# Conditional projection rebuilt as block-diagonal full-array matmuls in two rounds, with the PSUM evacuation and per-tile engine order reworked

A Trainium2 kernel in raw Bass, reviewed for correctness before it was run.

## The reference

~~~python
import numpy as np
import jax
import jax.numpy as jnp
def _softmax(x, axis=-1):
    return jax.nn.softmax(x, axis=axis)
def _gelu(x):
    return jax.nn.gelu(x, approximate=True)
def _silu(x):
    return jax.nn.silu(x)
def _sigmoid(x):
    return jax.nn.sigmoid(x)
def _layernorm(x, axis=-1, eps=1e-05):
    m = jnp.mean(x, axis=axis, keepdims=True)
    v = jnp.var(x, axis=axis, keepdims=True)
    return (x - m) / jnp.sqrt(v + eps)
def _scatter_add(tgt, idx, src, axis=0):
    return tgt.at[idx].add(src)
def _segment_sum(src, seg, n):
    return jax.ops.segment_sum(src, seg, n)
kernel_name = 'mk_adaln_ffn_d1_seqx_r4_3c47a5'
def setup_inputs(seed: int=0):
    np.random.seed(seed)
    _w = jnp.asarray
    def _rec_inputs():
        import jax
        import jax.numpy as jnp
        _rk = jax.random.key(seed)
        x = -7.109e-05 + 0.9999 * jax.random.normal(jax.random.fold_in(_rk, 1), (64, 64, 1024), jnp.float32)
        _lenS = 64 - jax.random.randint(jax.random.fold_in(_rk, 7), (64,), 0, max(1, 64 // 4) + 1, jnp.int32)
        _lenS2 = 64 - jax.random.randint(jax.random.fold_in(_rk, 8), (64,), 0, max(1, 64 // 4) + 1, jnp.int32)
        itok_B_0_15 = jax.random.randint(jax.random.fold_in(_rk, 11), (64,), 0, 16, jnp.int32)
        return (x, itok_B_0_15)
    x, itok_B_0_15 = _rec_inputs()
    def _L0_cond_setup():
        import jax, jax.numpy as jnp
        import numpy as np
        NUM_CONDITIONS = 16
        IN_CH = 64
        OUT_CH = 64
        B = 64
        T = 1024
        key = jax.random.key(seed)
        k_x, k_w, k_c = jax.random.split(key, 3)
        x = jax.random.normal(k_x, (B, IN_CH, T), dtype=jnp.float32)
        bound = float(np.sqrt(6.0 / IN_CH))
        weights = jax.random.uniform(k_w, (NUM_CONDITIONS, IN_CH, OUT_CH), dtype=jnp.float32, minval=-bound, maxval=bound)
        condition = jax.random.randint(k_c, (B,), 0, NUM_CONDITIONS, dtype=jnp.int64)
        return {'x': x, 'weights': weights, 'condition': condition}
    _L0_cond_all = _L0_cond_setup()
    _L0_cond_in = {k: v for k, v in _L0_cond_all.items() if k in ('weights',)}
    del _L0_cond_all
    def _L0_ffn_setup():
        import jax, jax.numpy as jnp
        import numpy as np
        import math
        B, S, IN, OUT = (4, 512, 1024, 1024)
        E, R, K = (8, 64, 128)
        SCALE = 64.0 / 64.0
        MULTIPLIER = 1.0
        key = jax.random.key(seed)
        ks = jax.random.split(key, 6)
        return {'x': jax.random.normal(ks[0], (B, S, IN), jnp.float32), 'W_org': jax.random.normal(ks[1], (OUT, IN), jnp.float32) * 0.02, 'lora_down': jax.random.normal(ks[2], (E, IN, R), jnp.float32) * 0.02, 'lora_up': jax.random.normal(ks[3], (E, R, OUT), jnp.float32) * 0.02, 'lora_keys': jax.random.normal(ks[4], (E, K), jnp.float32), 'Wq': jax.random.normal(ks[5], (K, IN), jnp.float32) * 0.02}
    _L0_ffn_all = _L0_ffn_setup()
    _L0_ffn_in = {k: v for k, v in _L0_ffn_all.items() if k in ('W_org', 'lora_down', 'lora_up', 'lora_keys', 'Wq')}
    del _L0_ffn_all
    return {'x': x, 'itok_B_0_15': itok_B_0_15, 'L0_cond_weights': _L0_cond_in['weights'], 'L0_ffn_W_org': _L0_ffn_in['W_org'], 'L0_ffn_lora_down': _L0_ffn_in['lora_down'], 'L0_ffn_lora_up': _L0_ffn_in['lora_up'], 'L0_ffn_lora_keys': _L0_ffn_in['lora_keys'], 'L0_ffn_Wq': _L0_ffn_in['Wq']}
def reference(x, itok_B_0_15, L0_cond_weights, L0_ffn_W_org, L0_ffn_lora_down, L0_ffn_lora_up, L0_ffn_lora_keys, L0_ffn_Wq):
    import jax
    import jax.numpy as jnp
    def _L0_cond_ref(x, weights, condition):
        import jax, jax.numpy as jnp
        import numpy as np
        NUM_CONDITIONS = 16
        IN_CH = 64
        OUT_CH = 64
        B = 64
        T = 1024
        W = weights[condition]
        return jnp.einsum('bct,bcd->bdt', x, W)
    def _L0_ffn_ref(x, W_org, lora_down, lora_up, lora_keys, Wq):
        import jax, jax.numpy as jnp
        import numpy as np
        import math
        B, S, IN, OUT = (4, 512, 1024, 1024)
        E, R, K = (8, 64, 128)
        SCALE = 64.0 / 64.0
        MULTIPLIER = 1.0
        base = jnp.einsum('bsi,oi->bso', x, W_org)
        q = jnp.einsum('bi,ki->bk', x.mean(axis=1), Wq)
        scores = jnp.einsum('bk,ek->be', q, lora_keys) / math.sqrt(K)
        coeffs = jax.nn.softmax(scores, axis=-1)
        h = jnp.einsum('bsi,eir->bser', x, lora_down)
        delta = jnp.einsum('be,bser,ero->bso', coeffs, h, lora_up)
        return base + delta * (SCALE * MULTIPLIER)
    x = x + _L0_ffn_ref(_L0_cond_ref(x, L0_cond_weights, itok_B_0_15), L0_ffn_W_org, L0_ffn_lora_down, L0_ffn_lora_up, L0_ffn_lora_keys, L0_ffn_Wq)
    return x
_drawn_inputs = setup_inputs
def setup_inputs(seed=0):
    import zlib
    import numpy as np
    out = dict(_drawn_inputs(seed))
    spreads = {}
    factors = {'L0_ffn_lora_keys': 8.0, 'L0_ffn_Wq': 8.0}
    for name, (base, spread) in spreads.items():
        noise = np.random.default_rng([zlib.crc32(name.encode()), seed]).standard_normal(out[name].shape)
        drawn = base * np.exp(spread * noise) if base else spread * noise
        out[name] = jnp.asarray(drawn.astype(out[name].dtype))
    for name, factor in factors.items():
        out[name] = (out[name] * factor).astype(out[name].dtype)
    return out
~~~

## The kernel before

This version passed the check below.

~~~python
from contextlib import ExitStack
import concourse.bass as bass
from concourse import mybir
P = 128
F32 = mybir.dt.float32
F32R = mybir.dt.float32r
I32 = mybir.dt.int32
ALU = mybir.AluOpType
ACT = mybir.ActivationFunctionType
AX = mybir.AxisListType
def adaln_ffn(
    nc: bass.Bass,
    x: bass.AP,
    cond: bass.AP,
    cond_w: bass.AP,
    w_org: bass.AP,
    lora_down: bass.AP,
    lora_up: bass.AP,
    lora_keys: bass.AP,
    wq: bass.AP,
    out: bass.AP,
):
    B, C, IN = x.shape
    NCOND = cond_w.shape[0]
    OUT = w_org.shape[0]
    E, _, R = lora_down.shape
    K = wq.shape[0]
    ER = E * R
    BT = P // C
    T = B // BT
    KC = IN // P
    EC = ER // P
    OC = OUT // P
    BANK = 512
    NH = OUT // BANK
    HK = KC // 2
    assert BT == 2 and NH == 2 and ER == BANK and KC * C == BANK and K == P and T % 2 == 0
    x_v = x.rearrange("(t b) c s -> t (b c) s", b=BT)
    out_v = out.rearrange("(t b) c s -> t (b c) s", b=BT)
    cond_v = cond.rearrange("(a b) -> a b", a=1)
    down_v = lora_down.rearrange("e (k p) r -> k p e r", p=P)
    up_v = lora_up.rearrange("(m a) r o -> m (a r) o", m=EC)
    org_v = w_org.rearrange("(c p) i -> c p i", p=P)
    DP = KC * ER // IN
    pieces = [("down", n) for n in range(DP)] + [("wq", 0)]
    pieces += [("org", n) for n in range(OC)] + [("up", n) for n in range(EC)]
    place = {piece: n for n, piece in enumerate(pieces)}
    RING = 5
    with ExitStack() as ctx:
        def sb(name, shape, dt=F32):
            return ctx.enter_context(nc.sbuf_tensor(name, shape, dt))
        def psum(name, shape):
            return ctx.enter_context(nc.psum_tensor(name, shape, F32))
        def sem(name):
            return ctx.enter_context(nc.semaphore(name))
        org_t = [sb(f"org_t_{s}", [P, KC, OUT], F32R) for s in "hl"]
        down = [sb(f"down_{s}", [P, KC, ER], F32R) for s in "hl"]
        up = [sb(f"up_{s}", [P, EC, OUT], F32R) for s in "hl"]
        gate = sb("gate", [P, E, KC])
        stage = sb("stage", [P, RING, IN])
        cond_sb = sb("cond_sb", [1, B], I32)
        x_sb = sb("x_sb", [P, 2, IN])
        cw_sb = sb("cw_sb", [P, 2, C])
        xs = [sb(f"x_{s}", [P, IN], F32R) for s in "hl"]
        cws = [sb(f"cw_{s}", [P, C], F32R) for s in "hl"]
        y = [sb(f"y_{s}", [P, 2, KC, P], F32R) for s in "hl"]
        g_sb = sb("g_sb", [P, ER])
        gt = [sb(f"gt_{s}", [P, EC, P], F32R) for s in "hl"]
        out_sb = sb("out_sb", [P, 2, OUT])
        ysum = sb("ysum", [P, BT, KC])
        yg = sb("yg", [P, BT, E, KC])
        z = sb("z", [P, BT, E])
        smax = sb("smax", [P, BT])
        sdiff = sb("sdiff", [P, BT, E])
        sexp = sb("sexp", [P, BT, E])
        ssum = sb("ssum", [P, BT])
        srec = sb("srec", [P, BT])
        coef = sb("coef", [P, E])
        ident = sb("ident", [P, P])
        ones = sb("ones", [P, P])
        keys_sb = sb("keys_sb", [E, K])
        keys_t = sb("keys_t", [K, E])
        y_ps = psum("y_ps", [P, BT, BANK])
        h_ps = psum("h_ps", [P, ER])
        gt_ps = psum("gt_ps", [P, BANK])
        o_ps = psum("o_ps", [P, NH, BANK])
        s_ps = psum("s_ps", [P, BANK])
        t_ps = psum("t_ps", [P, BANK])
        scores = s_ps[:, 0:BT * E].rearrange("p (b e) -> p b e", b=BT)
        keys_ps = s_ps[:, 64:64 + E]
        gate_ps = s_ps[:, 128:128 + KC * E].rearrange("p (k e) -> p k e", e=E)
        turn_ps = [gt_ps, t_ps]
        cond_loaded = sem("cond_loaded")
        keys_loaded = sem("keys_loaded")
        piece_loaded = [sem(f"piece_loaded_{n}") for n in range(len(pieces))]
        tile_loaded = [sem(f"tile_loaded_{p}") for p in range(2)]
        stored = [sem(f"stored_{p}") for p in range(2)]
        ident_zero = sem("ident_zero")
        ident_ready = sem("ident_ready")
        ones_ready = sem("ones_ready")
        keys_turned = sem("keys_turned")
        keys_ready = sem("keys_ready")
        gate_done = sem("gate_done")
        gate_ready = sem("gate_ready")
        org_turned = sem("org_turned")
        org_hi = sem("org_hi")
        org_lo = sem("org_lo")
        down_hi = sem("down_hi")
        down_lo = sem("down_lo")
        up_hi = sem("up_hi")
        up_lo = sem("up_lo")
        x_hi = sem("x_hi")
        x_lo = sem("x_lo")
        y_done = sem("y_done")
        y_hi = sem("y_hi")
        y_lo = sem("y_lo")
        y_summed = sem("y_summed")
        yg_ready = sem("yg_ready")
        z_ready = sem("z_ready")
        scores_done = sem("scores_done")
        smax_ready = sem("smax_ready")
        sdiff_ready = sem("sdiff_ready")
        sexp_ready = sem("sexp_ready")
        ssum_ready = sem("ssum_ready")
        srec_ready = sem("srec_ready")
        coef_ready = sem("coef_ready")
        h_done = sem("h_done")
        g_ready = sem("g_ready")
        g_turned = sem("g_turned")
        gt_hi = sem("gt_hi")
        gt_lo = sem("gt_lo")
        o_done = sem("o_done")
        out_ready = sem("out_ready")
        block = ctx.enter_context(nc.Block())
        @block.sync
        def _(sp):
            def load_tile(t, p):
                sp.dma_start(x_sb[:, p, :], x_v[t, :, :]).then_inc(tile_loaded[p], 16)
                for b in range(BT):
                    which = sp.value_load(cond_sb[0:1, bass.ds(BT * t + b, 1)], min_val=0, max_val=NCOND - 1)
                    sp.dma_start(cw_sb[b * C:(b + 1) * C, p, :], cond_w[which, :, :]).then_inc(tile_loaded[p], 16)
            def load_piece(kind, n):
                at = place[kind, n]
                slot = stage[:, at % RING, :]
                if at >= RING:
                    was, m = pieces[at - RING]
                    if was == "down":
                        sp.wait_ge(down_lo, m + 1)
                    elif was == "wq":
                        sp.wait_ge(gate_done, 1)
                    elif was == "org":
                        sp.wait_ge(org_turned, 2 * (m + 1))
                    else:
                        sp.wait_ge(up_lo, m + 1)
                if kind == "down":
                    for j in range(IN // ER):
                        sp.dma_start(slot[:, j * ER:(j + 1) * ER].rearrange("p (e r) -> p e r", e=E),
                                     down_v[n * (IN // ER) + j]).then_inc(piece_loaded[at], 16)
                elif kind == "wq":
                    sp.dma_start(slot, wq).then_inc(piece_loaded[at], 16)
                elif kind == "org":
                    sp.dma_start(slot, org_v[n]).then_inc(piece_loaded[at], 16)
                else:
                    sp.dma_start(slot, up_v[n]).then_inc(piece_loaded[at], 16)
            def tile(t, p, last=False):
                if not last:
                    sp.wait_ge(out_ready, 2 * t)
                    load_tile(t + 1, 1 - p)
                for h in range(NH):
                    sp.wait_ge(out_ready, 2 * t + h + 1)
                    sp.dma_start(out_v[t, :, h * BANK:(h + 1) * BANK],
                                 out_sb[:, p, h * BANK:(h + 1) * BANK]).then_inc(stored[p], 16)
            sp.dma_start(cond_sb[:, :], cond_v).then_inc(cond_loaded, 16)
            sp.wait_ge(cond_loaded, 16)
            load_tile(0, 0)
            for kind, n in pieces:
                load_piece(kind, n)
            tile(0, 0)
            with sp.Fori(0, T // 2 - 1) as i:
                for u in range(2):
                    tile(2 * i + (1 + u), (1 + u) % 2)
            tile(T - 1, 1, last=True)
            for p in range(2):
                sp.wait_ge(stored[p], 16 * NH * (T // 2))
        @block.gpsimd
        def _(pool):
            pool.memset(ident[:, :], 0.0).then_inc(ident_zero, 1)
            pool.memset(ones[:, :], 1.0).then_inc(ones_ready, 1)
            pool.wait_ge(ident_zero, 1)
            pool.affine_select(out=ident[:, :], in_=ident[:, :], compare_op=ALU.not_equal, fill=1.0,
                               base=0, pattern=[[-1, P]], channel_multiplier=1).then_inc(ident_ready, 1)
        @block.scalar
        def _(act):
            act.dma_start(keys_sb[:, :], lora_keys).then_inc(keys_loaded, 16)
            def split_x(t, p, n):
                act.wait_ge(tile_loaded[p], 48 * (n + 1))
                nc.scalar.activation(cws[0][:, :], cw_sb[:, p, :], ACT.Copy).then_inc(x_hi, 1)
                nc.scalar.activation(xs[0][:, :], x_sb[:, p, :], ACT.Copy).then_inc(x_hi, 1)
            def split_y(t, p):
                act.wait_ge(y_done, t + 1)
                for b in range(BT):
                    nc.scalar.activation(y[0][:, p, :, b * C:(b + 1) * C],
                                         y_ps[:, b, :].rearrange("p (k d) -> p k d", k=KC),
                                         ACT.Copy).then_inc(y_hi, 1)
            def exps(t):
                act.wait_ge(sdiff_ready, t + 1)
                nc.scalar.activation(sexp[:, :, :], sdiff[:, :, :], ACT.Exp,
                                     scale=1.0 / (C * float(K) ** 0.5)).then_inc(sexp_ready, 1)
            def split_g(t):
                act.wait_ge(g_turned, t + 1)
                nc.scalar.activation(gt[0][:, :, :], gt_ps[:, :].rearrange("p (m n) -> p m n", m=EC),
                                     ACT.Copy).then_inc(gt_hi, 1)
            def tile(t, p, n, last=False):
                if not last:
                    split_x(t + 1, 1 - p, n)
                split_g(t)
                if not last:
                    split_y(t + 1, 1 - p)
                    exps(t + 1)
            split_x(0, 0, 0)
            for n in range(DP):
                if n == 1:
                    split_y(0, 0)
                at = place["down", n]
                act.wait_ge(piece_loaded[at], 16 * (IN // ER))
                nc.scalar.activation(down[0][:, 2 * n:2 * n + 2, :],
                                     stage[:, at % RING, :].rearrange("p (k n) -> p k n", n=ER),
                                     ACT.Copy).then_inc(down_hi, 1)
            exps(0)
            for n in range(OC):
                for j in range(2):
                    act.wait_ge(org_turned, 2 * n + j + 1)
                    nc.scalar.activation(org_t[0][:, j * HK:(j + 1) * HK, n * P:(n + 1) * P],
                                         turn_ps[j][:, :].rearrange("p (k n) -> p k n", k=HK),
                                         ACT.Copy).then_inc(org_hi, 1)
            for n in range(EC):
                at = place["up", n]
                act.wait_ge(piece_loaded[at], 16)
                nc.scalar.activation(up[0][:, n, :], stage[:, at % RING, :], ACT.Copy).then_inc(up_hi, 1)
            tile(0, 0, 0)
            with act.Fori(0, T // 2 - 1) as i:
                for u in range(2):
                    tile(2 * i + (1 + u), (1 + u) % 2, i + 1)
            tile(T - 1, 1, T // 2 - 1, last=True)
        @block.vector
        def _(dve):
            def split_x(t, p, n):
                dve.wait_ge(tile_loaded[p], 48 * (n + 1))
                dve.wait_ge(x_hi, 2 * t + 1)
                nc.vector.tensor_tensor(cws[1][:, :], cw_sb[:, p, :], cws[0][:, :], ALU.subtract).then_inc(x_lo, 1)
                dve.wait_ge(x_hi, 2 * t + 2)
                nc.vector.tensor_tensor(xs[1][:, :], x_sb[:, p, :], xs[0][:, :], ALU.subtract).then_inc(x_lo, 1)
            def split_y(t, p):
                for b in range(BT):
                    src = y_ps[:, b, :].rearrange("p (k d) -> p k d", k=KC)
                    dve.wait_ge(y_hi, 2 * t + b + 1)
                    nc.vector.tensor_tensor(y[1][:, p, :, b * C:(b + 1) * C], src,
                                            y[0][:, p, :, b * C:(b + 1) * C], ALU.subtract).then_inc(y_lo, 1)
                    nc.vector.tensor_reduce(ysum[:, b, :], src, AX.X, ALU.add).then_inc(y_summed, 1)
            def gate_sums(t):
                dve.wait_ge(y_summed, 2 * t + 2)
                nc.vector.tensor_tensor(yg[:, :, :, :],
                                        ysum[:, :, :].unsqueeze(2).to_broadcast([P, BT, E, KC]),
                                        gate[:, :, :].unsqueeze(1).to_broadcast([P, BT, E, KC]),
                                        ALU.mult).then_inc(yg_ready, 1)
                dve.wait_ge(yg_ready, t + 1)
                nc.vector.tensor_reduce(z[:, :, :], yg[:, :, :, :], AX.X, ALU.add).then_inc(z_ready, 1)
            def softmax(t):
                dve.wait_ge(scores_done, t + 1)
                nc.vector.tensor_reduce(smax[:, :], scores, AX.X, ALU.max).then_inc(smax_ready, 1)
                dve.wait_ge(smax_ready, t + 1)
                nc.vector.tensor_tensor(sdiff[:, :, :], scores,
                                        smax[:, :].unsqueeze(2).to_broadcast([P, BT, E]),
                                        ALU.subtract).then_inc(sdiff_ready, 1)
                dve.wait_ge(sexp_ready, t + 1)
                nc.vector.tensor_reduce(ssum[:, :], sexp[:, :, :], AX.X, ALU.add).then_inc(ssum_ready, 1)
                dve.wait_ge(ssum_ready, t + 1)
                nc.vector.reciprocal(srec[:, :], ssum[:, :]).then_inc(srec_ready, 1)
                dve.wait_ge(srec_ready, t + 1)
                for b in range(BT):
                    rows = slice(b * C, (b + 1) * C)
                    nc.vector.tensor_scalar(coef[rows, :], sexp[rows, b, :], srec[rows, b:b + 1], None,
                                            ALU.mult).then_inc(coef_ready, 1)
            def scale_h(t):
                dve.wait_ge(coef_ready, 2 * t + 2)
                dve.wait_ge(h_done, t + 1)
                nc.vector.tensor_tensor(g_sb[:, :].rearrange("p (e r) -> p e r", e=E),
                                        h_ps[:, :].rearrange("p (e r) -> p e r", e=E),
                                        coef[:, :].unsqueeze(2).to_broadcast([P, E, R]),
                                        ALU.mult).then_inc(g_ready, 1)
            def split_g(t):
                dve.wait_ge(gt_hi, t + 1)
                nc.vector.tensor_tensor(gt[1][:, :, :], gt_ps[:, :].rearrange("p (m n) -> p m n", m=EC),
                                        gt[0][:, :, :], ALU.subtract).then_inc(gt_lo, 1)
            def add_x(t, p, h):
                cols = slice(h * BANK, (h + 1) * BANK)
                dve.wait_ge(o_done, 2 * t + h + 1)
                nc.vector.tensor_tensor(out_sb[:, p, cols], o_ps[:, h, :], x_sb[:, p, cols],
                                        ALU.add).then_inc(out_ready, 1)
            def tile(t, p, n, last=False, free=None):
                scale_h(t)
                if not last:
                    split_x(t + 1, 1 - p, n)
                split_g(t)
                if free is not None:
                    dve.wait_ge(stored[p], 16 * NH * free)
                add_x(t, p, 0)
                if not last:
                    split_y(t + 1, 1 - p)
                    gate_sums(t + 1)
                    softmax(t + 1)
                add_x(t, p, 1)
            split_x(0, 0, 0)
            for n in range(DP):
                if n == 1:
                    split_y(0, 0)
                at = place["down", n]
                dve.wait_ge(piece_loaded[at], 16 * (IN // ER))
                dve.wait_ge(down_hi, n + 1)
                nc.vector.tensor_tensor(down[1][:, 2 * n:2 * n + 2, :],
                                        stage[:, at % RING, :].rearrange("p (k n) -> p k n", n=ER),
                                        down[0][:, 2 * n:2 * n + 2, :], ALU.subtract).then_inc(down_lo, 1)
            dve.wait_ge(keys_turned, 1)
            nc.vector.tensor_copy(keys_t[:, :], keys_ps).then_inc(keys_ready, 1)
            dve.wait_ge(gate_done, 1)
            nc.vector.tensor_copy(gate[:, :, :].rearrange("p e k -> p k e"), gate_ps).then_inc(gate_ready, 1)
            dve.wait_ge(gate_ready, 1)
            gate_sums(0)
            softmax(0)
            for n in range(OC):
                for j in range(2):
                    dve.wait_ge(org_hi, 2 * n + j + 1)
                    dst = slice(j * HK, (j + 1) * HK), slice(n * P, (n + 1) * P)
                    nc.vector.tensor_tensor(org_t[1][:, dst[0], dst[1]],
                                            turn_ps[j][:, :].rearrange("p (k n) -> p k n", k=HK),
                                            org_t[0][:, dst[0], dst[1]], ALU.subtract).then_inc(org_lo, 1)
            for n in range(EC):
                at = place["up", n]
                dve.wait_ge(piece_loaded[at], 16)
                dve.wait_ge(up_hi, n + 1)
                nc.vector.tensor_tensor(up[1][:, n, :], stage[:, at % RING, :], up[0][:, n, :],
                                        ALU.subtract).then_inc(up_lo, 1)
            tile(0, 0, 0)
            tile(1, 1, 1)
            with dve.Fori(0, T // 2 - 1 - 1) as i:
                for u in range(2):
                    tile(2 * i + (2 + u), u, i + 1 + u, free=i + 1)
            tile(T - 2, 0, T // 2 - 1, free=T // 2 - 1)
            tile(T - 1, 1, T // 2, last=True, free=T // 2 - 1)
        @block.tensor
        def _(pe):
            PASSES = ((0, 0), (1, 0), (0, 1))
            def make_y(t):
                pe.wait_ge(x_hi, 2 * t + 2)
                pe.wait_ge(x_lo, 2 * t + 2)
                for k in range(KC):
                    for q, (s, m) in enumerate(PASSES):
                        for b in range(BT):
                            rows = slice(b * C, (b + 1) * C)
                            mm = nc.tensor.matmul(y_ps[:, b, k * C:(k + 1) * C],
                                                  xs[s][rows, k * P:(k + 1) * P], cws[m][rows, :],
                                                  start=(q == 0), stop=(q == len(PASSES) - 1))
                mm.then_inc(y_done, 1)
            def make_h(t, p, first=False):
                pe.wait_ge(y_hi, 2 * t + 2)
                pe.wait_ge(y_lo, 2 * t + 2)
                for k in range(KC):
                    if first and k % 2 == 0:
                        pe.wait_ge(down_lo, k // 2 + 1)
                    for q, (s, m) in enumerate(PASSES):
                        mm = nc.tensor.matmul(h_ps[:, :], y[s][:, p, k, :], down[m][:, k, :],
                                              start=(k == 0 and q == 0), stop=(k == KC - 1 and q == 2))
                mm.then_inc(h_done, 1)
            def base(t, p, h, ks):
                for k in ks:
                    for q, (s, m) in enumerate(PASSES):
                        nc.tensor.matmul(o_ps[:, h, :], y[s][:, p, k, :],
                                         org_t[m][:, k, h * BANK:(h + 1) * BANK],
                                         start=(k == 0 and q == 0), stop=False)
            def turn_g(t):
                pe.wait_ge(g_ready, t + 1)
                for m in range(EC):
                    mm = nc.tensor.transpose(gt_ps[:, m * P:(m + 1) * P], g_sb[:, m * P:(m + 1) * P], ident[:, :])
                mm.then_inc(g_turned, 1)
            def add_lora(t, h):
                pe.wait_ge(gt_hi, t + 1)
                pe.wait_ge(gt_lo, t + 1)
                for e in range(EC):
                    for q, (s, m) in enumerate(PASSES):
                        mm = nc.tensor.matmul(o_ps[:, h, :], gt[s][:, e, :],
                                              up[m][:, e, h * BANK:(h + 1) * BANK],
                                              start=False, stop=(e == EC - 1 and q == 2))
                mm.then_inc(o_done, 1)
            def make_scores(t):
                pe.wait_ge(z_ready, t + 1)
                nc.tensor.matmul(s_ps[:, 0:BT * E], ones[:, :], z[:, :, :].rearrange("p b e -> p (b e)"),
                                 start=True, stop=True).then_inc(scores_done, 1)
            def tile(t, p, last=False):
                make_h(t, p)
                rest(t, p, last)
            def rest(t, p, last=False):
                pe.wait_ge(out_ready, 2 * t)
                base(t, p, 0, range(HK))
                turn_g(t)
                base(t, p, 0, range(HK, KC))
                add_lora(t, 0)
                if not last:
                    pe.wait_ge(y_summed, 2 * t + 2)
                    make_y(t + 1)
                base(t, p, 1, range(KC))
                if not last:
                    make_scores(t + 1)
                add_lora(t, 1)
            pe.wait_ge(ident_ready, 1)
            pe.wait_ge(keys_loaded, 16)
            nc.tensor.transpose(keys_ps, keys_sb[:, :], ident[0:E, 0:E]).then_inc(keys_turned, 1)
            make_y(0)
            make_h(0, 0, first=True)
            pe.wait_ge(keys_ready, 1)
            at = place["wq", 0]
            pe.wait_ge(piece_loaded[at], 16)
            for k in range(KC):
                mm = nc.tensor.matmul(gate_ps[:, k, :], stage[:, at % RING, k * P:(k + 1) * P], keys_t[:, :],
                                      start=True, stop=True)
            mm.then_inc(gate_done, 1)
            pe.wait_ge(ones_ready, 1)
            pe.wait_ge(gate_ready, 1)
            make_scores(0)
            for n in range(OC):
                at = place["org", n]
                pe.wait_ge(piece_loaded[at], 16)
                for j in range(2):
                    if n >= 1:
                        pe.wait_ge(org_lo, 2 * (n - 1) + j + 1)
                    for k in range(HK):
                        mm = nc.tensor.transpose(turn_ps[j][:, k * P:(k + 1) * P],
                                                 stage[:, at % RING, (j * HK + k) * P:(j * HK + k + 1) * P],
                                                 ident[:, :])
                    mm.then_inc(org_turned, 1)
            pe.wait_ge(org_hi, 2 * OC)
            pe.wait_ge(org_lo, 2 * OC)
            pe.wait_ge(up_hi, EC)
            pe.wait_ge(up_lo, EC)
            rest(0, 0)
            with pe.Fori(0, T // 2 - 1) as i:
                for u in range(2):
                    tile(2 * i + (1 + u), (1 + u) % 2)
            tile(T - 1, 1, last=True)
_INS = ['x', 'itok_B_0_15', 'L0_cond_weights', 'L0_ffn_W_org', 'L0_ffn_lora_down', 'L0_ffn_lora_up',
        'L0_ffn_lora_keys', 'L0_ffn_Wq']
def kernel(**inputs):
    import numpy as _np
    import concourse.bacc as _bacc
    from concourse import mybir as _mybir
    from concourse.bass_utils import run_bass_kernel_spmd as _run
    nc = _bacc.Bacc("TRN2", target_bir_lowering=False, num_devices=1)
    arrays, args = {}, []
    for name in _INS:
        a = _np.ascontiguousarray(inputs[name])
        arrays[f"in_{name}_dram"] = a
        args.append(nc.dram_tensor(f"in_{name}_dram", a.shape, _mybir.dt.from_np(a.dtype), kind="ExternalInput").ap())
    shape = inputs['x'].shape
    args.append(nc.dram_tensor("out_0_dram", shape, _mybir.dt.float32, kind="ExternalOutput").ap())
    adaln_ffn(nc, *args)
    r = _run(nc, [arrays], core_ids=[0])
    return r.results[0]["out_0_dram"]
~~~

## The change

The per-sample 64-row matmuls of the conditional projection become 128-row matmuls. The two samples' weights sit on the diagonal blocks of a zeroed tile, and the high and low weight parts stand side by side, so one 256-column pass covers both. Each tile's projection now runs in two rounds of four chunks through the same two PSUM banks. ScalarE copies out the low-weight half, VectorE adds the two halves into an SBUF buffer, and the high/low split and the sums read that buffer. The rounds are interleaved with the base matmuls so that TensorE has work while a round is evacuated.

~~~diff
--- before.py
+++ after.py
@@ -32,10 +32,12 @@
     EC = ER // P
     OC = OUT // P
     BANK = 512
     NH = OUT // BANK
+    YR = 2
+    YC = KC // YR
     HK = KC // 2
-    assert BT == 2 and NH == 2 and ER == BANK and KC * C == BANK and K == P and T % 2 == 0
+    assert BT == 2 and NH == 2 and ER == BANK and YC * 2 * P == 2 * BANK and K == P and T % 2 == 0
     x_v = x.rearrange("(t b) c s -> t (b c) s", b=BT)
     out_v = out.rearrange("(t b) c s -> t (b c) s", b=BT)
     cond_v = cond.rearrange("(a b) -> a b", a=1)
     down_v = lora_down.rearrange("e (k p) r -> k p e r", p=P)
@@ -59,16 +61,18 @@
         gate = sb("gate", [P, E, KC])
         stage = sb("stage", [P, RING, IN])
         cond_sb = sb("cond_sb", [1, B], I32)
         x_sb = sb("x_sb", [P, 2, IN])
-        cw_sb = sb("cw_sb", [P, 2, C])
+        cw_sb = sb("cw_sb", [P, 2, BT, C])
         xs = [sb(f"x_{s}", [P, IN], F32R) for s in "hl"]
-        cws = [sb(f"cw_{s}", [P, C], F32R) for s in "hl"]
+        cws = sb("cws", [P, 2, BT * C], F32R)
+        y_part = sb("y_part", [P, YC, P])
+        y_full = sb("y_full", [P, YC, P])
         y = [sb(f"y_{s}", [P, 2, KC, P], F32R) for s in "hl"]
         g_sb = sb("g_sb", [P, ER])
         gt = [sb(f"gt_{s}", [P, EC, P], F32R) for s in "hl"]
         out_sb = sb("out_sb", [P, 2, OUT])
-        ysum = sb("ysum", [P, BT, KC])
+        ysum = sb("ysum", [P, KC, BT])
         yg = sb("yg", [P, BT, E, KC])
         z = sb("z", [P, BT, E])
         smax = sb("smax", [P, BT])
         sdiff = sb("sdiff", [P, BT, E])
@@ -79,9 +83,9 @@
         ident = sb("ident", [P, P])
         ones = sb("ones", [P, P])
         keys_sb = sb("keys_sb", [E, K])
         keys_t = sb("keys_t", [K, E])
-        y_ps = psum("y_ps", [P, BT, BANK])
+        y_ps = psum("y_ps", [P, YC, 2, P])
         h_ps = psum("h_ps", [P, ER])
         gt_ps = psum("gt_ps", [P, BANK])
         o_ps = psum("o_ps", [P, NH, BANK])
         s_ps = psum("s_ps", [P, BANK])
@@ -110,9 +114,12 @@
         up_hi = sem("up_hi")
         up_lo = sem("up_lo")
         x_hi = sem("x_hi")
         x_lo = sem("x_lo")
+        cw_zeroed = sem("cw_zeroed")
         y_done = sem("y_done")
+        y_copied = sem("y_copied")
+        y_added = sem("y_added")
         y_hi = sem("y_hi")
         y_lo = sem("y_lo")
         y_summed = sem("y_summed")
         yg_ready = sem("yg_ready")
@@ -137,9 +144,9 @@
             def load_tile(t, p):
                 sp.dma_start(x_sb[:, p, :], x_v[t, :, :]).then_inc(tile_loaded[p], 16)
                 for b in range(BT):
                     which = sp.value_load(cond_sb[0:1, bass.ds(BT * t + b, 1)], min_val=0, max_val=NCOND - 1)
-                    sp.dma_start(cw_sb[b * C:(b + 1) * C, p, :], cond_w[which, :, :]).then_inc(tile_loaded[p], 16)
+                    sp.dma_start(cw_sb[b * C:(b + 1) * C, p, b, :], cond_w[which, :, :]).then_inc(tile_loaded[p], 16)
             def load_piece(kind, n):
                 at = place[kind, n]
                 slot = stage[:, at % RING, :]
                 if at >= RING:
@@ -171,8 +178,9 @@
                     sp.dma_start(out_v[t, :, h * BANK:(h + 1) * BANK],
                                  out_sb[:, p, h * BANK:(h + 1) * BANK]).then_inc(stored[p], 16)
             sp.dma_start(cond_sb[:, :], cond_v).then_inc(cond_loaded, 16)
             sp.wait_ge(cond_loaded, 16)
+            sp.wait_ge(cw_zeroed, 1)
             load_tile(0, 0)
             for kind, n in pieces:
                 load_piece(kind, n)
             tile(0, 0)
@@ -183,8 +191,9 @@
             for p in range(2):
                 sp.wait_ge(stored[p], 16 * NH * (T // 2))
         @block.gpsimd
         def _(pool):
+            pool.memset(cw_sb[:, :, :, :], 0.0).then_inc(cw_zeroed, 1)
             pool.memset(ident[:, :], 0.0).then_inc(ident_zero, 1)
             pool.memset(ones[:, :], 1.0).then_inc(ones_ready, 1)
             pool.wait_ge(ident_zero, 1)
             pool.affine_select(out=ident[:, :], in_=ident[:, :], compare_op=ALU.not_equal, fill=1.0,
@@ -193,16 +202,17 @@
         def _(act):
             act.dma_start(keys_sb[:, :], lora_keys).then_inc(keys_loaded, 16)
             def split_x(t, p, n):
                 act.wait_ge(tile_loaded[p], 48 * (n + 1))
-                nc.scalar.activation(cws[0][:, :], cw_sb[:, p, :], ACT.Copy).then_inc(x_hi, 1)
+                nc.scalar.activation(cws[:, 0, :], cw_sb[:, p, :, :].rearrange("p b d -> p (b d)"),
+                                     ACT.Copy).then_inc(x_hi, 1)
                 nc.scalar.activation(xs[0][:, :], x_sb[:, p, :], ACT.Copy).then_inc(x_hi, 1)
-            def split_y(t, p):
-                act.wait_ge(y_done, t + 1)
-                for b in range(BT):
-                    nc.scalar.activation(y[0][:, p, :, b * C:(b + 1) * C],
-                                         y_ps[:, b, :].rearrange("p (k d) -> p k d", k=KC),
-                                         ACT.Copy).then_inc(y_hi, 1)
+            def split_y(t, p, r):
+                act.wait_ge(y_done, YR * t + r + 1)
+                nc.scalar.activation(y_part[:, :, :], y_ps[:, :, 1, :], ACT.Copy).then_inc(y_copied, 1)
+                act.wait_ge(y_added, YR * t + r + 1)
+                nc.scalar.activation(y[0][:, p, r * YC:(r + 1) * YC, :], y_full[:, :, :],
+                                     ACT.Copy).then_inc(y_hi, 1)
             def exps(t):
                 act.wait_ge(sdiff_ready, t + 1)
                 nc.scalar.activation(sexp[:, :, :], sdiff[:, :, :], ACT.Exp,
                                      scale=1.0 / (C * float(K) ** 0.5)).then_inc(sexp_ready, 1)
@@ -214,14 +224,15 @@
                 if not last:
                     split_x(t + 1, 1 - p, n)
                 split_g(t)
                 if not last:
-                    split_y(t + 1, 1 - p)
+                    for r in range(YR):
+                        split_y(t + 1, 1 - p, r)
                     exps(t + 1)
             split_x(0, 0, 0)
             for n in range(DP):
-                if n == 1:
-                    split_y(0, 0)
+                if n < YR:
+                    split_y(0, 0, n)
                 at = place["down", n]
                 act.wait_ge(piece_loaded[at], 16 * (IN // ER))
                 nc.scalar.activation(down[0][:, 2 * n:2 * n + 2, :],
                                      stage[:, at % RING, :].rearrange("p (k n) -> p k n", n=ER),
@@ -246,22 +257,29 @@
         def _(dve):
             def split_x(t, p, n):
                 dve.wait_ge(tile_loaded[p], 48 * (n + 1))
                 dve.wait_ge(x_hi, 2 * t + 1)
-                nc.vector.tensor_tensor(cws[1][:, :], cw_sb[:, p, :], cws[0][:, :], ALU.subtract).then_inc(x_lo, 1)
+                nc.vector.tensor_tensor(cws[:, 1, :], cw_sb[:, p, :, :].rearrange("p b d -> p (b d)"),
+                                        cws[:, 0, :], ALU.subtract).then_inc(x_lo, 1)
                 dve.wait_ge(x_hi, 2 * t + 2)
                 nc.vector.tensor_tensor(xs[1][:, :], x_sb[:, p, :], xs[0][:, :], ALU.subtract).then_inc(x_lo, 1)
-            def split_y(t, p):
-                for b in range(BT):
-                    src = y_ps[:, b, :].rearrange("p (k d) -> p k d", k=KC)
-                    dve.wait_ge(y_hi, 2 * t + b + 1)
-                    nc.vector.tensor_tensor(y[1][:, p, :, b * C:(b + 1) * C], src,
-                                            y[0][:, p, :, b * C:(b + 1) * C], ALU.subtract).then_inc(y_lo, 1)
-                    nc.vector.tensor_reduce(ysum[:, b, :], src, AX.X, ALU.add).then_inc(y_summed, 1)
+            def split_y(t, p, r):
+                n = YR * t + r + 1
+                chunks = slice(r * YC, (r + 1) * YC)
+                dve.wait_ge(y_copied, n)
+                nc.vector.tensor_tensor(y_full[:, :, :], y_ps[:, :, 0, :], y_part[:, :, :],
+                                        ALU.add).then_inc(y_added, 1)
+                dve.wait_ge(y_added, n)
+                nc.vector.tensor_reduce(ysum[:, chunks, :],
+                                        y_full[:, :, :].rearrange("p k (b d) -> p k b d", b=BT),
+                                        AX.X, ALU.add).then_inc(y_summed, 1)
+                dve.wait_ge(y_hi, n)
+                nc.vector.tensor_tensor(y[1][:, p, chunks, :], y_full[:, :, :], y[0][:, p, chunks, :],
+                                        ALU.subtract).then_inc(y_lo, 1)
             def gate_sums(t):
-                dve.wait_ge(y_summed, 2 * t + 2)
+                dve.wait_ge(y_summed, YR * t + YR)
                 nc.vector.tensor_tensor(yg[:, :, :, :],
-                                        ysum[:, :, :].unsqueeze(2).to_broadcast([P, BT, E, KC]),
+                                        ysum[:, :, :].rearrange("p k b -> p b k").unsqueeze(2).to_broadcast([P, BT, E, KC]),
                                         gate[:, :, :].unsqueeze(1).to_broadcast([P, BT, E, KC]),
                                         ALU.mult).then_inc(yg_ready, 1)
                 dve.wait_ge(yg_ready, t + 1)
                 nc.vector.tensor_reduce(z[:, :, :], yg[:, :, :, :], AX.X, ALU.add).then_inc(z_ready, 1)
@@ -305,16 +323,18 @@
                 if free is not None:
                     dve.wait_ge(stored[p], 16 * NH * free)
                 add_x(t, p, 0)
                 if not last:
-                    split_y(t + 1, 1 - p)
+                    for r in range(YR):
+                        split_y(t + 1, 1 - p, r)
                     gate_sums(t + 1)
+                add_x(t, p, 1)
+                if not last:
                     softmax(t + 1)
-                add_x(t, p, 1)
             split_x(0, 0, 0)
             for n in range(DP):
-                if n == 1:
-                    split_y(0, 0)
+                if n < YR:
+                    split_y(0, 0, n)
                 at = place["down", n]
                 dve.wait_ge(piece_loaded[at], 16 * (IN // ER))
                 dve.wait_ge(down_hi, n + 1)
                 nc.vector.tensor_tensor(down[1][:, 2 * n:2 * n + 2, :],
@@ -349,22 +369,23 @@
             tile(T - 1, 1, T // 2, last=True, free=T // 2 - 1)
         @block.tensor
         def _(pe):
             PASSES = ((0, 0), (1, 0), (0, 1))
-            def make_y(t):
-                pe.wait_ge(x_hi, 2 * t + 2)
-                pe.wait_ge(x_lo, 2 * t + 2)
-                for k in range(KC):
-                    for q, (s, m) in enumerate(PASSES):
-                        for b in range(BT):
-                            rows = slice(b * C, (b + 1) * C)
-                            mm = nc.tensor.matmul(y_ps[:, b, k * C:(k + 1) * C],
-                                                  xs[s][rows, k * P:(k + 1) * P], cws[m][rows, :],
-                                                  start=(q == 0), stop=(q == len(PASSES) - 1))
+            def make_y(t, r):
+                if r == 0:
+                    pe.wait_ge(x_hi, 2 * t + 2)
+                    pe.wait_ge(x_lo, 2 * t + 2)
+                for k in range(YC):
+                    for s in range(2):
+                        mm = nc.tensor.matmul(y_ps[:, k, :, :].rearrange("p h n -> p (h n)"),
+                                              xs[s][:, (r * YC + k) * P:(r * YC + k + 1) * P],
+                                              cws[:, :, :].rearrange("p h n -> p (h n)"),
+                                              start=(k % 2 == 0 and s == 0), stop=(k % 2 == 1 and s == 1),
+                                              skip_group_check=True)
                 mm.then_inc(y_done, 1)
             def make_h(t, p, first=False):
-                pe.wait_ge(y_hi, 2 * t + 2)
-                pe.wait_ge(y_lo, 2 * t + 2)
+                pe.wait_ge(y_hi, YR * t + YR)
+                pe.wait_ge(y_lo, YR * t + YR)
                 for k in range(KC):
                     if first and k % 2 == 0:
                         pe.wait_ge(down_lo, k // 2 + 1)
                     for q, (s, m) in enumerate(PASSES):
@@ -404,18 +425,23 @@
                 turn_g(t)
                 base(t, p, 0, range(HK, KC))
                 add_lora(t, 0)
                 if not last:
-                    pe.wait_ge(y_summed, 2 * t + 2)
-                    make_y(t + 1)
-                base(t, p, 1, range(KC))
+                    make_y(t + 1, 0)
+                base(t, p, 1, range(HK))
+                if not last:
+                    pe.wait_ge(y_added, YR * (t + 1) + 1)
+                    make_y(t + 1, 1)
+                base(t, p, 1, range(HK, KC))
+                add_lora(t, 1)
                 if not last:
                     make_scores(t + 1)
-                add_lora(t, 1)
             pe.wait_ge(ident_ready, 1)
             pe.wait_ge(keys_loaded, 16)
             nc.tensor.transpose(keys_ps, keys_sb[:, :], ident[0:E, 0:E]).then_inc(keys_turned, 1)
-            make_y(0)
+            make_y(0, 0)
+            pe.wait_ge(y_added, 1)
+            make_y(0, 1)
             make_h(0, 0, first=True)
             pe.wait_ge(keys_ready, 1)
             at = place["wq", 0]
             pe.wait_ge(piece_loaded[at], 16)
~~~

## The check

The check is the build for the chip, then a run in the instruction-level simulator with its race detector on. The run must end, and the outputs must be finite and agree with the reference within bounds. The ways it can end:

A. it passes
B. a data race: two accesses to the same memory (SBUF, PSUM or DRAM) that nothing orders, a PSUM bank conflict among them
C. a semaphore race: a wait that different increments can meet, or an increment or clear that is not ordered with a wait and can change what the wait sees
D. deadlock or hang: instructions wait on each other for ever, whether the build finds the cycle, the simulator stops, or the run times out
E. NaN or inf turns up in an output or on the way
F. wrong values: finite, but they differ from the reference by more than the check allows
G. a read of memory that was never written or still holds another tile's data, or an access out of bounds
H. the build refuses the kernel: no space, an operand or instruction that the hardware rules do not allow, or a check of the builder such as low-precision accumulation
I. the chip stops the program with an error

## The review, before the run

**Layout.** `cw_sb` is `[P, 2, BT, C]`, and each DMA fills only `cw_sb[b*C:(b+1)*C, p, b, :]`. The product therefore has columns `(h, b, d)`, and `y_full[:, k, b*C+d]` matches the old order of `y`. The passes s=0,1 against `[hi|lo]` give all four products, so precision is no worse than with three passes.

**Off-diagonal zeros.** Pool clears both parities and raises `cw_zeroed`. SP waits on it before `load_tile(0, 0)`, and readers are ordered behind it through `tile_loaded`. No later DMA touches those blocks.

**Accumulation bits.** `y_ps` keeps two banks, and PSUM stays at exactly 8.
- Chunks k=0,1 share bank 0 and k=2,3 share bank 1. Each output is 1 KiB, so none crosses a bank.
- `start` falls on k even, s=0. The PSUM page of the Trainium skill says this clears the bits of the whole bank over the written quadrants.
- The odd chunk's first matmul then overwrites and its second adds. Both rounds repeat this, so nothing stale is added.
- `skip_group_check=True` covers the unusual start/stop pattern.

**`y_ps` reuse.**
- Round 1 waits `y_added >= 2t+1`. That add follows `y_copied`, so both readers are finished.
- `make_y(t+1, 0)` has no wait of its own on the readers. `make_h(t)` earlier waited `y_hi >= 2t+2`, and ScalarE raises that only after `y_added` 2t+2.
- ScalarE and VectorE never read these banks together, because the add waits `y_copied`.

**`xs`, `cws`.** ScalarE's `split_x(t+1)` follows its own `split_y(t, ·, 1)`, which waited `y_done >= 2t+2`. VectorE's follows `y_copied` 2t+2. TensorE has finished round 1 in both cases.

**`y_part`.** The next copy comes after `act.wait_ge(y_added, n)`, so it is safe.

**`y_full`.** The add at n+1 comes after VectorE waited `y_hi` n, so ScalarE's read is over.
- VectorE's own reduce and subtract of round 0 are followed by round 1's add with no wait on `y_summed` or `y_lo`.
- This is write-after-read on one in-order engine: the earlier instruction reads first. The read-after-write cases do have `dve.wait_ge(y_added, n)`.
- This is the place that deserves the least trust.

**`ysum`, `z`, scores.** `gate_sums` waits `y_summed >= 2t+2`, two per tile. The transposed broadcast of `ysum` is `[P, 2, 8, 8]` with three free dimensions, as before. `make_scores(t+1)` waits `z_ready`, which comes before `add_x(t, p, 1)` in VectorE order.

**Deadlock, tile t.**
- TensorE: `o_done` 2t+1, round 0, half of base, wait `y_added` 2t+3, round 1, rest of base, `o_done` 2t+2, scores.
- VectorE: `add_x` 0, round 0, round 1, `gate_sums`, `add_x` 1, softmax.
- ScalarE: copy, wait for the add, round, twice, then exp.
- Each wait has its producer earlier in this order. `add_x` 1 needs only `add_lora(t, 1)`, which needs no later VectorE work.
- Prologue: `make_y(0, 1)` needs `y_added` 1, which VectorE gives at n=0. Both engines run round 1 at n=1 before `make_h` needs `y_hi`, `y_lo` 2. With DP=4 both rounds fit.
- The last tile skips both sides consistently.

**Tile reload.** SP reloads a parity only after `out_ready >= 2t`. `add_x(t-1, 1)` and `split_x(t-1)` have then read `x_sb` and `cw_sb`.

**Split accumulation of `o_ps`.** `base(t, p, 1, ...)` is cut at HK, but `start` stays at k=0, q=0. `make_y` between the halves writes other banks.

**Space.** SBUF comes to about 207,700 bytes per partition, or 202.8 KiB. The SBUF page gives about 208 KiB usable. Three more semaphores fit easily.

**Operand rules.** VectorE's add has one PSUM input. ScalarE's and VectorE's reads span two banks, which the skill's Advanced Engine Details and Errata page permits in one instruction. The FP32R operands `cws` and `xs` still come from instructions with an FP32R output.

**Numerics and NaN.** Zero blocks multiply finite x. Every column of `y_ps` is written before it is read.

Remaining doubt: how strictly same-engine write-after-read on `y_full` is judged, and whether the builder accepts the grouping.

A 86%, B 5%, C 1%, D 2%, E 1%, F 2%, G 1%, H 2%, I 0%

Forecast: A

## The result

The version failed with a data race.

~~~text
RaceCondition: Single-core race (core 0)
WRITE(y_full) without proper synchronization with prior op READ(y_full) which is DVE instruction #5, but this WRITE is only synchronized with DVE instructions through #3.
Prior Instruction I-455 : DVE TensorTensor wait:S[y_hi]>=1 out=[dt.float32r@y_l_set:[[2048, 128], [1, 512]]] in=[dt.float32@y_full_set:[[512, 128], [1, 512]], dt.float32r@y_h_set:[[2048, 128], [1, 512]]] op=AluOpType.subtract  update:S[y_lo]++1
Current Instruction I-460 : DVE TensorTensor wait:S[y_copied]>=2 out=[dt.float32@y_full_set:[[512, 128], [1, 512]]] in=[dt.float32@y_ps_set:[[1024, 128], [256, 4], [1, 128]], dt.float32@y_part_set:[[512, 128], [1, 512]]] op=AluOpType.add  update:S[y_added]++1
~~~

## The repair

A later version passed the same check. Against the failing version:

~~~diff
--- before.py
+++ after.py
@@ -66,7 +66,7 @@
         xs = [sb(f"x_{s}", [P, IN], F32R) for s in "hl"]
         cws = sb("cws", [P, 2, BT * C], F32R)
         y_part = sb("y_part", [P, YC, P])
-        y_full = sb("y_full", [P, YC, P])
+        y_full = sb("y_full", [P, YR, YC, P])
         y = [sb(f"y_{s}", [P, 2, KC, P], F32R) for s in "hl"]
         g_sb = sb("g_sb", [P, ER])
         gt = [sb(f"gt_{s}", [P, EC, P], F32R) for s in "hl"]
@@ -210,7 +210,7 @@
                 act.wait_ge(y_done, YR * t + r + 1)
                 nc.scalar.activation(y_part[:, :, :], y_ps[:, :, 1, :], ACT.Copy).then_inc(y_copied, 1)
                 act.wait_ge(y_added, YR * t + r + 1)
-                nc.scalar.activation(y[0][:, p, r * YC:(r + 1) * YC, :], y_full[:, :, :],
+                nc.scalar.activation(y[0][:, p, r * YC:(r + 1) * YC, :], y_full[:, r, :, :],
                                      ACT.Copy).then_inc(y_hi, 1)
             def exps(t):
                 act.wait_ge(sdiff_ready, t + 1)
@@ -266,14 +266,14 @@
                 n = YR * t + r + 1
                 chunks = slice(r * YC, (r + 1) * YC)
                 dve.wait_ge(y_copied, n)
-                nc.vector.tensor_tensor(y_full[:, :, :], y_ps[:, :, 0, :], y_part[:, :, :],
+                nc.vector.tensor_tensor(y_full[:, r, :, :], y_ps[:, :, 0, :], y_part[:, :, :],
                                         ALU.add).then_inc(y_added, 1)
                 dve.wait_ge(y_added, n)
                 nc.vector.tensor_reduce(ysum[:, chunks, :],
-                                        y_full[:, :, :].rearrange("p k (b d) -> p k b d", b=BT),
+                                        y_full[:, r, :, :].rearrange("p k (b d) -> p k b d", b=BT),
                                         AX.X, ALU.add).then_inc(y_summed, 1)
                 dve.wait_ge(y_hi, n)
-                nc.vector.tensor_tensor(y[1][:, p, chunks, :], y_full[:, :, :], y[0][:, p, chunks, :],
+                nc.vector.tensor_tensor(y[1][:, p, chunks, :], y_full[:, r, :, :], y[0][:, p, chunks, :],
                                         ALU.subtract).then_inc(y_lo, 1)
             def gate_sums(t):
                 dve.wait_ge(y_summed, YR * t + YR)
~~~

## Which parts matter

Each of these was run through the same check:

- only the part of the repair at lines 69 to 69 (from `y_full = sb("y_full", [P, YC, P])`) of the failing version: was refused by the build ("AssertionError: activation free size mismatch: AP[0] has 512 elements per partition, AP[1] has 1024 elements per partition /   line 490, in kernel: adaln_ffn(nc, *args) /   line 201, in adaln_ffn: @block.scalar")
- only the part of the repair at lines 213 to 213 (from `nc.scalar.activation(y[0][:, p, r * YC:(r + 1) * YC, :], y_full[:, :, `) of the failing version: was refused by the build ("IndexError: too many indices for AP: access pattern is 3-dimensional, but 4 were indexed /   line 490, in kernel: adaln_ffn(nc, *args) /   line 201, in adaln_ffn: @block.scalar")
- only the part of the repair at lines 269 to 269 (from `nc.vector.tensor_tensor(y_full[:, :, :], y_ps[:, :, 0, :], y_part[:, :`) of the failing version: was refused by the build ("IndexError: too many indices for AP: access pattern is 3-dimensional, but 4 were indexed /   line 490, in kernel: adaln_ffn(nc, *args) /   line 256, in adaln_ffn: @block.vector")
- only the part of the repair at lines 273 to 276 (from `y_full[:, :, :].rearrange("p k (b d) -> p k b d", b=BT),`) of the failing version: was refused by the build ("IndexError: too many indices for AP: access pattern is 3-dimensional, but 4 were indexed /   line 490, in kernel: adaln_ffn(nc, *args) /   line 256, in adaln_ffn: @block.vector")
- the repair without its part at lines 69 to 69 (from `y_full = sb("y_full", [P, YC, P])`) of the failing version: was refused by the build ("IndexError: too many indices for AP: access pattern is 3-dimensional, but 4 were indexed /   line 490, in kernel: adaln_ffn(nc, *args) /   line 201, in adaln_ffn: @block.scalar")
- the repair without its part at lines 213 to 213 (from `nc.scalar.activation(y[0][:, p, r * YC:(r + 1) * YC, :], y_full[:, :, `) of the failing version: was refused by the build ("AssertionError: activation free size mismatch: AP[0] has 512 elements per partition, AP[1] has 1024 elements per partition /   line 490, in kernel: adaln_ffn(nc, *args) /   line 201, in adaln_ffn: @block.scalar")

## Why

**The fault.** `y_full` is a single buffer, `[P, YC, P]`, and VectorE refills it in each of the two rounds of a tile. In `split_y` round r does three things:
- it adds into `y_full`, raising `y_added`;
- it reduces `y_full`, raising `y_summed`;
- it subtracts `y[0]` from `y_full`, raising `y_lo`.

Round 1's add overwrites the whole buffer, and the one wait in `split_y` before it is `dve.wait_ge(y_copied, n)`. No wait that VectorE has passed by then covers round 0's reduce or subtract.

**The message, counted out.** Counting VectorE's compute instructions from 1 gives this order:
- `split_x(0, 0, 0)` gives #1 and #2.
- Round 0 of tile 0 (n=1) gives the add #3, the reduce #4 and the subtract #5.
- The `down` subtract of the first trip is #6, and round 1's add (n=2) is #7.

The two instructions named fit. The prior one waits `S[y_hi]>=1` and reads `y_full`, so it is #5. The current one waits `S[y_copied]>=2` and writes `y_full`.

"Only synchronized ... through #3" follows from the waits:
- VectorE itself waited `y_added` 1, which is #3.
- `y_copied` 2 comes from ScalarE after `y_done` 2 and after its own wait for `y_added` 1; `y_hi` 1 and `down_hi` 1, which VectorE also waited, come from ScalarE after that same wait.
- `y_done` 2 comes from `make_y(0, 1)`, which TensorE issues after `pe.wait_ge(y_added, 1)`.

Every path ends at the add #3. The reduce #4 is outside that limit too, though the message names only #5.

`y_lo` is observed by TensorE in `make_h`, which comes after `make_y(0, 1)`, so it is too late. `y_summed` is first waited on in `gate_sums`, after both rounds. By the code, the loop tiles have the same gap, with the two rounds back to back. The check stopped at tile 0, so that is not shown by a run.

**The repair.** `y_full` gains a round axis, `[P, YR, YC, P]`, and every access is indexed with `r`. Round 1's add now writes bytes that round 0 never touches. The same half is next written one tile later.

That reuse is ordered. `make_h(t)` waits `pe.wait_ge(y_lo, YR * t + YR)` before TensorE reaches `make_y(t+1, 0)`. The next `y_done`, `y_copied` and add all follow from there. The reduces precede the subtracts on VectorE, and `gate_sums` also waits on `y_summed`. So the repair removes the overlap itself and does not merely hide it from the checker.

**What the runs of parts show.** Every part tried was refused by the build for a shape or index mismatch:
- the declaration, the ScalarE read, the add and the VectorE reads, each alone;
- the repair without the declaration, and the repair without the ScalarE read.

The runs therefore show that none of the four parts builds alone, and that neither the declaration nor the ScalarE read can be left out; the repair without the add or without the VectorE reads was not run. They do not isolate one line as the cure. By the code, the declaration and the add's destination move the write, and the changed reads follow it.

The block-diagonal `cw_sb`, the accumulation flags, `y_ps`, `y_part` and the `add_x` reorder are unchanged in the version that passed. They have no part in this fault.

**Alternative.** A `dve.wait_ge(y_lo, YR * t + r)` before the add would keep one buffer. Not run.

## On a chip

Nothing shown settles whether a chip would return wrong values. The code leaves the order of round 1's write and round 0's reads to VectorE's own pipeline, and the chip measurements given for two unwaited VectorE instructions on the same data concern a read after a write, not a write after a read. The race detector's objection is certain; harm on silicon is neither shown nor ruled out.

## The review in hindsight

The review found the exact pair and called it the place of least trust, yet gave B 5% and forecast A. It wrote that "VectorE's own reduce and subtract of round 0 are followed by round 1's add with no wait on `y_summed` or `y_lo`." It then closed the point with "This is write-after-read on one in-order engine: the earlier instruction reads first." That assumed issue order counts as ordering for an overwrite. No line of code and no page was cited for it.

The code gave a way to test the assumption. Listing what VectorE had observed before the second add yields no VectorE instruction later than the first add: `y_added` 1, directly and through `y_hi` 1, `down_hi` 1 and `y_copied` 2.

The kernel's other VectorE scratch buffers show the contrast. Each overwrite of data that VectorE itself wrote and read is closed by a semaphore, for example:
- `yg` through `z_ready` and `scores_done`;
- `smax` through `sdiff_ready` and `sexp_ready`;
- `ysum` through `yg_ready`.

`y_full` between rounds is the one that lacks such a chain. The ScalarE read of `y_full` was checked correctly, through `y_hi`.

## What to carry to other kernels

When a change makes one engine refill a scratch buffer several times per tile, check the overwrite as strictly as the read: every earlier reader, those on the same engine included, needs a completed wait (or, for those on the same engine, an explicit drain) before the next write. List the highest instruction of that engine which any passed wait proves finished, directly or through other engines, and compare it with the last reader. When each round is given its own slice, check that the next reuse of that slice lies behind waits that cover every reader of it.
